# A change to a kernel

A Trainium2 kernel in Tile for eight cores. Each change is traced through the code before it is run; then its result is given, and at the end why.

## The inputs

From the reference program:

~~~python
kernel_name = 'mk_seq_preln_d1_jaxref_r8_8e1583'
~~~

The reference program's inputs, by name, type and shape, before any split over the cores:

~~~text
L0_attn_x: bfloat16 [16, 256, 128]
L0_attn_Wq: bfloat16 [128, 128]
L0_attn_bq: bfloat16 [128]
L0_attn_Wk: bfloat16 [128, 128]
L0_attn_bk: bfloat16 [128]
L0_attn_Wv: bfloat16 [128, 128]
L0_attn_bv: bfloat16 [128]
L0_attn_Wo: bfloat16 [128, 128]
L0_attn_bo: bfloat16 [128]
L0_ffn_Wg: bfloat16 [128, 8]
L0_ffn_Ws1: bfloat16 [128, 256]
L0_ffn_Ws3: bfloat16 [128, 256]
L0_ffn_Ws2: bfloat16 [256, 128]
L0_ffn_We1: bfloat16 [8, 128, 256]
L0_ffn_We3: bfloat16 [8, 128, 256]
L0_ffn_We2: bfloat16 [8, 256, 128]
~~~

## The kernel

This version passes the check below.

~~~python
import numpy as np
from concourse import mybir
BF = mybir.dt.bfloat16
HF = mybir.dt.float16
F32 = mybir.dt.float32
ACT = mybir.ActivationFunctionType
OP = mybir.AluOpType
ET = mybir.EngineType
AX = mybir.AxisListType
H, DH, S, D, FF, E = 16, 8, 256, 128, 256, 8
SCALE = 1.0 / float(np.sqrt(DH))
def input_shard_spec():
    return {"L0_attn_x": (("core_a", "core_b", "hbm"), None, None)}
def _constants():
    p = np.arange(128)
    t = np.arange(2)
    pos = np.concatenate([(2 * p[None, :] + t[:, None]).reshape(-1), np.arange(S)]).astype(np.float32)
    inv = (1.0 / 10000.0 ** (np.arange(0, DH, 2, dtype=np.float32) / DH)).astype(np.float32)
    pair = (p % 8) // 2
    freq = np.where(pair % 2 == 0, inv[0], inv[2]).astype(np.float32)
    ang = freq[:, None] * pos[None, :]
    sign = np.where(p % 2 == 0, -1.0, 1.0).astype(np.float32)
    mask = np.zeros((128, 4), np.float32)
    mask[p, (p % 32) // 8] = 1.0
    cs = [np.cos(ang), np.sin(ang) * sign[:, None]]
    return np.concatenate([np.eye(128, dtype=np.float32), mask] + [c[:, S * s:S * s + S] for s in range(2) for c in cs],
                          axis=1).astype(np.float16)
def kernel(tc, ins, outs):
    nc = tc.nc
    V, A, G, T, SP = nc.vector, nc.scalar, nc.gpsimd, nc.tensor, nc.sync
    x = ins["L0_attn_x"]
    out = outs[0]
    cb_d = nc.inline_tensor(_constants(), name="cb_tab")
    with tc.sbuf_pool(name="const", bufs=1) as cp, tc.sbuf_pool(name="work", bufs=2) as wp, \
            tc.psum_pool(name="pM", bufs=2) as pM, tc.psum_pool(name="pA", bufs=1) as pA:
        order_ = tc.manual_schedule(engines={ET.PE, ET.Activation, ET.DVE, ET.Pool, ET.SP})
        order_.__enter__()
        xs = cp.tile([128, 2, 2, 128], BF, name="xs")
        cb = cp.tile([128, 132], HF, name="cb")
        rope = [cp.tile([128, 2, 256], HF, name="rope%d" % s) for s in range(2)]
        W = {n: cp.tile([128, 128], BF, name="W" + n) for n in "qkvo"}
        brow = cp.tile([128, 4, 128], BF, name="brow")
        Wg = cp.tile([128, 8], BF, name="Wg")
        W1 = cp.tile([128, 9, 256], BF, name="W1")
        W3 = cp.tile([128, 9, 256], BF, name="W3")
        W2 = cp.tile([128, 9, 2, 128], BF, name="W2")
        W3s = cp.tile([128, 256], HF, name="W3s")
        def ldx(s):
            SP.dma_start(out=xs[:, s], in_=x[s, :, :].rearrange(("(p t) d -> p t d", "(t p) d -> p t d")[s], t=2))
        def ldw(n):
            SP.dma_start(out=W[n][:], in_=ins["L0_attn_W" + n][:, :])
        ldx(0)
        SP.dma_start(out=cb[:], in_=cb_d[:, 0:132])
        ldw("k")
        ldw("q")
        SP.dma_start(out=rope[0][:].rearrange("p a b -> p (a b)"), in_=cb_d[:, 132:644])
        ldw("v")
        ldx(1)
        ident = cb[:, 0:128]
        warm = cp.tile([128, 128], BF, name="warm")
        tiny = cp.tile([128, 4], F32, name="tiny")
        eps = cp.tile([128, 1], F32, name="eps")
        ones = cp.tile([128, 256], HF, name="ones")
        mhalf = cp.tile([128, 2], F32, name="mhalf")
        va = cp.tile([128, 2, 2, 16, 9], HF, name="va")
        mask = cp.tile([128, 4, 256], HF, name="mask")
        Wsw = {n: cp.tile([128, 128], BF, name="Wsw" + n) for n in "kq"}
        bsw = cp.tile([128, 2, 128], BF, name="bsw")
        G.memset(brow[:, 0:2], 0.0)
        V.memset(brow[:, 2:4], 0.0)
        for i, n in enumerate("kq"):
            G.dma_start(out=brow[0:1, i], in_=ins["L0_attn_b" + n][:].unsqueeze(0))
        SP.dma_start(out=brow[0:1, 2], in_=ins["L0_attn_bv"][:].unsqueeze(0))
        ldw("o")
        SP.dma_start(out=brow[0:1, 3], in_=ins["L0_attn_bo"][:].unsqueeze(0))
        SP.dma_start(out=rope[1][:].rearrange("p a b -> p (a b)"), in_=cb_d[:, 644:1156])
        SP.dma_start(out=Wg[:], in_=ins["L0_ffn_Wg"][:, :])
        SP.dma_start(out=W1[:, 8], in_=ins["L0_ffn_Ws1"][:, :])
        SP.dma_start(out=W3[:, 8], in_=ins["L0_ffn_Ws3"][:, :])
        SP.dma_start(out=W2[:, 8], in_=ins["L0_ffn_Ws2"][:, :].rearrange("(p c) d -> p c d", c=2))
        SP.dma_start(out=W1[:, 0:8], in_=ins["L0_ffn_We1"][:, :, :].rearrange("e d f -> d e f"))
        SP.dma_start(out=W3[:, 0:8], in_=ins["L0_ffn_We3"][:, :, :].rearrange("e d f -> d e f"))
        SP.dma_start(out=W2[:, 0:8], in_=ins["L0_ffn_We2"][:, :, :].rearrange("e (p c) d -> p e c d", c=2))
        V.memset(warm[:], 0.0)
        V.memset(tiny[:], 1.0)
        V.memset(eps[:], 1e-5)
        V.memset(bsw[:], 0.0)
        V.memset(ones[:], 1.0)
        V.memset(mhalf[:], -0.5)
        V.memset(va[:, :, :, :, 8], 1.0)
        A.activation(tiny[:, 2:3], tiny[:, 0:1], ACT.Sqrt)
        def swap_w(n, eng):
            d2 = Wsw[n][:].rearrange("p (a b) -> p a b", b=2)
            s2 = W[n][:].rearrange("p (a b) -> p a b", b=2)
            for b in range(2):
                eng.tensor_copy(d2[:, :, b], s2[:, :, 1 - b])
        bd = bsw[0:1].rearrange("p i (a b) -> p i a b", b=2)
        bs = brow[0:1, 0:2].rearrange("p i (a b) -> p i a b", b=2)
        for b in range(2):
            G.tensor_copy(bd[:, :, :, b], bs[:, :, :, 1 - b])
        swap_w("k", G)
        G.tensor_copy(mask[:], cb[:, 128:132].unsqueeze(2).to_broadcast([128, 4, 256]))
        def pm(name="pm"):
            return pM.tile([128, 512], F32, name="pm")
        warm4 = warm[:].unsqueeze(1).to_broadcast([128, 4, 128])
        gt = [cp.tile([128, 2, 16], F32, name="gt%d" % s) for s in range(2)]
        rp = [cp.tile([128, 2, 8], F32, name="rp%d" % s) for s in range(2)]
        def warmup(n):
            wps = pm()
            for _ in range(n):
                T.matmul(wps[:], warm[:], warm4, start=True, stop=True)
        warmup(6)
        acc = [pA.tile([128, 512], F32, name="acc%d" % s) for s in range(2)]
        xn = [cp.tile([128, 2, 128], HF, name="xn%d" % s) for s in range(2)]
        xnT = [cp.tile([128, 256], HF, name="xnT%d" % s) for s in range(2)]
        rot = {n: [cp.tile([128, 256], HF, name="rot%s%d" % (n, s)) for s in range(2)] for n in "kq"}
        qz = [cp.tile([128, 16, 256], HF, name="qz%d" % s) for s in range(2)]
        V.memset(qz[0][:, 0:4], 0.0)
        st2 = {}
        mv1 = [cp.tile([128, 2, 2], F32, name="mv1%d" % s) for s in range(2)]
        rs1 = [cp.tile([128, 2], F32, name="rs1%d" % s) for s in range(2)]
        def stats1(s):
            mv, rs = mv1[s], rs1[s]
            st = wp.tile([128, 2, 6], F32, name="st1")
            for t in range(2):
                V.bn_stats(st[:, t], xs[:, s, t])
            if s == 1:
                st2["st1"] = st
                return
            for t in range(2):
                V.bn_aggr(mv[:, t], st[:, t])
            if s == 0:
                sd = wp.tile([128, 2], F32, name="sd")
                A.activation(sd[:], mv[:, :, 1], ACT.Sqrt, bias=eps[:])
                A.activation(tiny[:, 3:4], tiny[:, 0:1], ACT.Exp)
                V.reciprocal(rs[:], sd[:])
        def aggr1(t):
            V.bn_aggr(mv1[1][:, t], st2["st1"][:, t])
        def rstd1():
            ve = wp.tile([128, 2], F32, name="ve")
            V.tensor_scalar(ve[:], mv1[1][:, :, 1], 1e-5, None, OP.add)
            G.tensor_tensor(rs1[1][:], ve[:], mhalf[:], OP.pow)
        def norm1(s):
            for t in range(2):
                V.tensor_scalar(xn[s][:, t], xs[:, s, t], mv1[s][:, t, 0:1], rs1[s][:, t:t + 1], OP.subtract, OP.mult)
        def trans(src, dst, eng=None):
            p = pm()
            pb = p[:].bitcast(HF)
            for t in range(2):
                T.transpose(pb[:, t * 128:(t + 1) * 128], src(t), ident)
            if eng is A:
                A.copy(dst[:], pb[:, 0:256])
            else:
                V.tensor_copy(dst[:], pb[:, 0:256])
        def xT(s):
            trans(lambda t: xn[s][:, t], xnT[s])
        pp = {}
        def proj_b(n):
            i = "kq".index(n)
            p = pp[n, 0] = acc[1 - i]
            T.matmul(p[:, 0:256], brow[:, i], ones[:], start=True, stop=False, skip_group_check=True)
        def proj_s(n):
            T.matmul(pp[n, 0][:, 256:512], bsw[:, "kq".index(n)], ones[:], start=False, stop=False,
                     skip_group_check=True)
        def proj_w(n, s):
            if s:
                pp[n, s] = pm()
            p = pp[n, s]
            T.matmul(p[:, 0:256], W[n][:], xnT[s][:], start=bool(s), stop=True, skip_group_check=True)
            T.matmul(p[:, 256:512], Wsw[n][:], xnT[s][:], start=False, stop=True, skip_group_check=True)
        bcol = cp.tile([128, 4], F32, name="bcol")
        bvc = cp.tile([128, 1], BF, name="bvc")
        bo2 = cp.tile([128, 128], HF, name="bo2")
        G.memset(bo2[:], 0.0)
        def bias_cols():
            p = pm()
            rows = [brow[:, 0], bsw[:, 0], brow[:, 1], bsw[:, 1], brow[:, 2]]
            for j, r in enumerate(rows):
                T.matmul(p[:, j:j + 1], r, ones[:, 0:1], start=(j == 0), stop=True, skip_group_check=True)
            V.tensor_copy(bcol[:], p[:, 0:4])
            V.tensor_copy(bvc[:], p[:, 4:5])
        def bias_out():
            p = pm()
            T.matmul(p[0:1, 0:128], bvc[:], W["o"][:], start=True, stop=False, skip_group_check=True)
            T.matmul(p[0:1, 0:128], ones[:, 0:1], brow[:, 3], start=False, stop=True, skip_group_check=True)
            V.tensor_copy(bo2[0:1], p[0:1, 0:128])
        rr = {}
        kc = cp.tile([128, 512], HF, name="kc")
        qc = cp.tile([128, 256], HF, name="qc")
        rr["q", 0] = cp.tile([128, 2, 256], HF, name="rq")
        def ropem(n, s, a, b):
            if (n, s) not in rr:
                rr[n, s] = wp.tile([128, 2, 256], HF, name="r")
            r = rr[n, s]
            if s:
                for h in range(2):
                    V.scalar_tensor_tensor(r[:, h, a:b], pp[n, s][:, 256 * h + a:256 * h + b],
                                           bcol[:, 2 * "kq".index(n) + h:2 * "kq".index(n) + h + 1],
                                           rope[s][:, h, a:b], OP.add, OP.mult)
                return
            pv_ = kc[:].rearrange("p (h c) -> p h c", h=2)
            V.tensor_tensor(r[:, :, a:b], pv_[:, :, a:b], rope[s][:, :, a:b], OP.mult)
        def ropea(n, s, a, b):
            r = rr[n, s]
            V.tensor_tensor(rot[n][s][:, a:b], r[:, 0, a:b], r[:, 1, a:b], OP.add)
        def qgroup(s, g, a=0, n=4, eng=None):
            r = slice(32 * g, 32 * g + 32)
            (eng or V).tensor_tensor(qz[s][r, 4 * g + a:4 * g + a + n],
                                     rot["q"][s][r].unsqueeze(1).to_broadcast([32, n, 256]), mask[r, a:a + n], OP.mult)
        def vproj(s, eng=None):
            p = pm()
            for t in range(2):
                o = p[:, t * 128:(t + 1) * 128]
                T.matmul(o, xnT[s][:, t * 128:(t + 1) * 128], W["v"][:], start=(t == 0), stop=True,
                         skip_group_check=True)
            (A.copy if eng is A else V.tensor_copy)(
                va[:, s, :, :, 0:8], p[:, 0:256].rearrange("p (t h e) -> p t h e", t=2, h=16))
        oT = [cp.tile([128, 256], HF, name="oT%d" % s) for s in range(2)]
        xn2T = [cp.tile([128, 256], HF, name="xn2T%d" % s) for s in range(2)]
        xw = [cp.tile([128, 8, 256], BF, name="xw%d" % s) for s in range(2)]
        o_ = [cp.tile([128, 2, 16, 8], HF, name="o%d" % s) for s in range(2)]
        xn2 = [cp.tile([128, 2, 128], HF, name="xn2%d" % s) for s in range(2)]
        w = [cp.tile([128, 2, 8], HF, name="w%d" % s) for s in range(2)]
        wT = [cp.tile([16, 128], HF, name="wT%d" % s) for s in range(2)]
        wd = [nc.dram_tensor("wd%d" % s, [16, 128], HF) for s in range(2)]
        wB = [cp.tile([128, 2, 8, 128], HF, name="wB%d" % s) for s in range(2)]
        outsb = cp.tile([128, 2, 2, 128], BF, name="outsb")
        ob0 = cp.tile([128, 258], BF, name="ob0")
        V.memset(ob0[:, 256:258], 1.0)
        every = [cp.tile([128, 8, n], BF, name="every%d" % i) for i, n in enumerate((258, 256))]
        pv = [acc[s][:, 0:288].rearrange("p (t h e) -> p t h e", t=2, h=16) for s in range(2)]
        rcs = [cp.tile([128, 2, 16], F32, name="rc%d" % s) for s in range(2)]
        okc = cp.tile([128, 2, 32], HF, name="okc")
        flag = cp.tile([1, 1], mybir.dt.int32, name="flag")
        def m_rec(s, src=None):
            V.reciprocal(rcs[s][:], (pv[s] if src is None else src)[:, :, :, 8])
        def m_check(s):
            rc = rcs[s][:].rearrange("p t h -> p (t h)")
            lo = wp.tile([128, 32], F32, name="lo")
            G.tensor_scalar(lo[:], rc, 1e18, None, OP.is_le)
            hi = wp.tile([128, 32], F32, name="hi")
            G.tensor_scalar(hi[:], rc, 1e-30, None, OP.is_ge)
            G.tensor_tensor(okc[:, s], lo[:], hi[:], OP.mult)
        okm = cp.tile([128, 1], HF, name="okm")
        def m_ok():
            V.tensor_reduce(okm[:], okc[:].rearrange("p s c -> p (s c)"), AX.X, OP.min)
        def m_ok2():
            p = pm()
            T.matmul(p[:, 0:1], ones[:, 0:128], okm[:], start=True, stop=True)
            V.tensor_scalar(ob0[:, 256:257], p[:, 0:1], 127.5, None, OP.is_ge)
        def m_flag():
            mn = wp.tile([1, 1], F32, name="mn")
            V.tensor_reduce(mn[:], every[0][0:1, :, 256], AX.X, OP.min)
            V.tensor_scalar(flag[:], mn[:], 0.5, None, OP.is_lt)
        def m_norm(s, src=None):
            rc = rcs[s]
            V.tensor_tensor(o_[s][:], (pv[s] if src is None else src)[:, :, :, 0:8], rc[:].unsqueeze(3).to_broadcast([128, 2, 16, 8]),
                            OP.mult)
        def m_oT(s, eng=None):
            trans(lambda t: o_[s][:, t].rearrange("p h e -> p (h e)"), oT[s], eng)
        y_ = {}
        def m_res():
            if "all" not in y_:
                y_["all"] = pA.tile([128, 2, 2, 128], F32, name="acc0")
            for s in range(2):
                y_[s] = y_["all"][:, s]
                for t in range(2):
                    T.matmul(y_[s][:, t], ident, xs[:, s, t], start=(s + t == 0), stop=False, skip_group_check=True)
                    T.matmul(y_[s][:, t], ones[:, 0:128], bo2[:], start=False, stop=False, skip_group_check=True)
        def m_wo(s):
            for t in range(2):
                T.matmul(y_[s][:, t], oT[s][:, t * 128:(t + 1) * 128], W["o"][:], start=False, stop=True,
                         skip_group_check=True)
        def m_stats(s, pool=True):
            p = y_[s].rearrange("p t d -> p (t d)")
            mv = wp.tile([128, 2, 2], F32, name="mv2")
            st = wp.tile([128, 2, 6], F32, name="st2")
            for t in range(2):
                V.bn_stats(st[:, t], p[:, t * 128:(t + 1) * 128])
            for t in range(2):
                V.bn_aggr(mv[:, t], st[:, t])
            ve = wp.tile([128, 2], F32, name="ve")
            (G if s and pool else V).tensor_scalar(ve[:], mv[:, :, 1], 1e-5, None, OP.add)
            rs = wp.tile([128, 2], F32, name="rs2")
            if pool:
                G.tensor_tensor(rs[:], ve[:], mhalf[:], OP.pow)
            else:
                sd = wp.tile([128, 2], F32, name="sd2")
                A.activation(sd[:], ve[:], ACT.Sqrt)
                V.reciprocal(rs[:], sd[:])
            st2["mv", s] = (mv, rs)
        def m_xn2(s):
            p = y_[s].rearrange("p t d -> p (t d)")
            mv, rs = st2["mv", s]
            if s == 1:
                nm = wp.tile([128, 2], F32, name="nm")
                V.scalar_tensor_tensor(nm[:], mv[:, :, 0], -1.0, rs[:], OP.mult, OP.mult)
                for t in range(2):
                    A.activation(xn2[s][:, t], p[:, t * 128:(t + 1) * 128], ACT.Identity, bias=nm[:, t:t + 1],
                                 scale=rs[:, t:t + 1])
                return
            for t in range(2):
                V.tensor_scalar(xn2[s][:, t], p[:, t * 128:(t + 1) * 128], mv[:, t, 0:1], rs[:, t:t + 1],
                                OP.subtract, OP.mult)
        def m_x2T(s, eng=None):
            trans(lambda t: xn2[s][:, t], xn2T[s], eng)
        nz = cp.tile([128, 8], BF, name="nz")
        G.memset(nz[:], 1e-20 / 128)
        def m_gate(s):
            pg = pm()
            for t in range(2):
                o = pg[:, t * 8:(t + 1) * 8]
                T.matmul(o, xn2T[s][:, t * 128:(t + 1) * 128], Wg[:], start=(t == 0), stop=(s == 0),
                         skip_group_check=True)
                if s == 1:
                    T.matmul(o, ones[:, 0:128], nz[:], start=False, stop=True, skip_group_check=True)
            st2["g", s] = pg
        def m_top2(s):
            m_top2a(s)
            m_top2b(s)
            m_top2c(s)
        def m_top2a(s):
            pg = st2["g", s]
            g8 = gt[s][:, :, 0:8]
            if s == 0:
                eg = wp.tile([128, 16], F32, name="eg")
                A.activation(eg[:], pg[:, 0:16], ACT.Exp, scale=-1.0)
                e1 = wp.tile([128, 16], F32, name="e1")
                V.tensor_scalar(e1[:], eg[:], 1.0, None, OP.add)
                V.reciprocal(g8, e1[:].rearrange("p (t e) -> p t e", t=2))
            else:
                sg = wp.tile([128, 16], F32, name="sg")
                A.activation(sg[:], pg[:, 0:16], ACT.Silu)
                rx = wp.tile([128, 16], F32, name="rx")
                V.reciprocal(rx[:], pg[:, 0:16])
                st2["x", s] = (sg, rx)
        def m_top2b(s):
            g8 = gt[s][:, :, 0:8]
            if s == 1:
                sg, rx = st2["x", s]
                V.tensor_tensor(g8, sg[:].rearrange("p (t e) -> p t e", t=2),
                                rx[:].rearrange("p (t e) -> p t e", t=2), OP.mult)
            m8 = wp.tile([128, 2, 8], F32, name="m8")
            for t in range(2):
                V.max(m8[:, t], gt[s][:, t, 0:8])
            st2["m", s] = m8
        def m_top2c(s):
            g8 = gt[s][:, :, 0:8]
            m8 = st2["m", s]
            V.tensor_copy(rp[s][:, :, 0:2], m8[:, :, 0:2])
            den = wp.tile([128, 2], F32, name="den")
            V.tensor_tensor(den[:], m8[:, :, 0], m8[:, :, 1], OP.add)
            rd = wp.tile([128, 2], F32, name="rd")
            V.reciprocal(rd[:], den[:])
            rep = wp.tile([128, 2, 16], F32, name="rep")
            for t in range(2):
                V.match_replace(rep[:, t], rp[s][:, t], gt[s][:, t], 0.0)
            df = wp.tile([128, 2, 8], F32, name="df")
            V.tensor_tensor(df[:], g8, rep[:, :, 0:8], OP.subtract)
            V.scalar_tensor_tensor(w[s][:], df[:], 1.0 / 3.0, rd[:].unsqueeze(2).to_broadcast([128, 2, 8]),
                                   OP.mult, OP.mult)
        def m_wT(s):
            p = pm()
            pb = p[:].bitcast(HF)
            T.transpose(pb[0:16, 0:128], w[s][:].rearrange("p t e -> p (t e)"), ident)
            V.tensor_copy(wT[s][:], pb[0:16, 0:128])
            SP.dma_start(out=wd[s][:, :], in_=wT[s][:])
            for t in (0, 1) if s == 0 else (1,):
                SP.dma_start(out=wB[s][:, t, 4:8].rearrange("p e n -> p (e n)"),
                             in_=wd[s][8 * t + 4:8 * t + 8, :].flatten().unsqueeze(0).to_broadcast([128, 512]))
        def x_pool(s, e0, e1, eng, ts=(0, 1)):
            for t in ts:
                eng.tensor_tensor(xw[s][:, e0:e1, t * 128:(t + 1) * 128], wB[s][:, t, e0:e1],
                                  xn2T[s][:, t * 128:(t + 1) * 128].unsqueeze(1).to_broadcast([128, e1 - e0, 128]),
                                  OP.mult)
        def m_xw(s, ep):
            pw = (pM if ep == 0 else pA).tile([128, 2, 256], F32, name="pm" if ep == 0 else "acc1")
            for ei in range(2):
                for t in range(2):
                    e = 2 * ep + ei
                    T.matmul(pw[:, ei, t * 128:(t + 1) * 128], w[s][:, t, e:e + 1].to_broadcast([128, 128]),
                             ident, start=True, stop=True, skip_group_check=True)
            V.tensor_tensor(xw[s][:, 2 * ep:2 * ep + 2], pw[:],
                            xn2T[s][:].unsqueeze(1).to_broadcast([128, 2, 256]), OP.mult)
        def m_xq(s, t, e0):
            pw = (pM if e0 == 0 else pA).tile([128, 4, 128], F32, name="pm" if e0 == 0 else "acc1")
            for ei in range(4):
                T.matmul(pw[:, ei], w[s][:, t, e0 + ei:e0 + ei + 1].to_broadcast([128, 128]), ident,
                         start=True, stop=True, skip_group_check=True)
            n = slice(t * 128, (t + 1) * 128)
            V.tensor_tensor(xw[s][:, e0:e0 + 4, n], pw[:], xn2T[s][:, n].unsqueeze(1).to_broadcast([128, 4, 128]),
                            OP.mult)
        stats1(0)
        norm1(0)
        proj_b("k")
        proj_b("q")
        warmup(1)
        xT(0)
        swap_w("q", V)
        G.memset(qz[0][:, 4:8], 0.0)
        stats1(1)
        G.memset(qz[0][:, 8:12], 0.0)
        proj_s("k")
        qsw = pm()
        T.matmul(qsw[:, 0:256], bsw[:, 1], ones[:], start=True, stop=False, skip_group_check=True)
        T.matmul(pp["q", 0][:, 0:256], W["q"][:], xnT[0][:], start=False, stop=True, skip_group_check=True)
        T.matmul(qsw[:, 0:256], Wsw["q"][:], xnT[0][:], start=False, stop=True, skip_group_check=True)
        proj_w("k", 0)
        A.copy(qc[:], qsw[:, 0:256])
        for a in (0, 128):
            A.copy(kc[:].rearrange("p (h c) -> p h c", h=2)[:, :, a:a + 128],
                   pp["k", 0][:].rearrange("p (h c) -> p h c", h=2)[:, :, a:a + 128])
        V.tensor_tensor(rr["q", 0][:, 0], pp["q", 0][:, 0:256], rope[0][:, 0], OP.mult)
        aggr1(0)
        V.tensor_tensor(rr["q", 0][:, 1], qc[:], rope[0][:, 1], OP.mult)
        ropea("q", 0, 0, 256)
        ropem("k", 0, 0, 128)
        ropea("k", 0, 0, 128)
        qgroup(0, 0, 0, 2)
        aggr1(1)
        rstd1()
        G.memset(qz[0][:, 12:16], 0.0)
        for g in range(4):
            G.memset(qz[1][:, 4 * g:4 * g + 4], 0.0)
        for s in range(2):
            for i in range(8):
                G.memset(gt[s][:, :, 8 + i:9 + i], -1.0 - i)
                if i < 6:
                    G.memset(rp[s][:, :, 2 + i:3 + i], -1.0 - i)
        G.tensor_scalar(W3s[:], W3[:, 8], 1.0 / 3.0, 0.0, OP.mult, OP.add)
        qgroup(0, 0, 2, 2)
        ropem("k", 0, 128, 256)
        ropea("k", 0, 128, 256)
        qgroup(0, 1)
        norm1(1)
        qgroup(0, 2)
        vproj(0, A)
        warmup(5)
        units = [(s, kt, list(range(4 * g, 4 * g + 4))) for s in range(2) for g in range(4) for kt in range(2)]
        with tc.psum_pool(name="pS", bufs=1) as pS:
            ps_ = {}
            wide = (5, 6, 13, 15)
            pe_ = {}
            def score(i, a):
                s, kt, hs = units[i]
                b = (2 * i + a) % 4
                if i not in wide:
                    ps_[i, a] = pS.tile([128, 2, 256], F32, name="ps%d" % b, offset=2048 * b)[:]
                elif a == 0:
                    pair = pS.tile([128, 2, 2, 256], F32, name="pw%d" % b, offset=2048 * b)
                    ps_[i, 0], ps_[i, 1], ps_[i, 2] = pair[:, 0], pair[:, 1], pair[:]
                h = hs[2 * a]
                T.matmul(ps_[i, a], rot["k"][s][:, kt * 128:(kt + 1) * 128], qz[s][:, h:h + 2], start=True, stop=True)
            def expo(i, a):
                if a == 0:
                    pe_[i] = wp.tile([128, 4, 256], BF, name="pe", bufs=3)
                if i not in wide:
                    A.activation(pe_[i][:, 2 * a:2 * a + 2], ps_[i, a], ACT.Exp, scale=SCALE)
                elif a == 1:
                    A.activation(pe_[i][:].rearrange("p (b h) q -> p b h q", h=2), ps_[i, 2], ACT.Exp, scale=SCALE)
            def pvmm(i):
                s, kt, hs = units[i]
                for a, h in enumerate(hs):
                    for qt in range(2):
                        T.matmul(pv[s][:, qt, h], pe_[i][:, a, qt * 128:(qt + 1) * 128],
                                 va[:, s, kt, h], start=(i % 8 == 0 and a + qt == 0),
                                 stop=(kt == 1), skip_group_check=True)
            between_exp = {14: [lambda: m_top2a(0)]}
            between_score = {7: [lambda: pvmm(7)], 13: [lambda: m_gate(0)]}
            after_score = {
                8: [lambda: m_oT(0)],
                9: [lambda: m_wo(0), lambda: m_stats(0)],
                12: [lambda: m_x2T(0)],
            }
            extra = {
                0: [lambda: xT(1), bias_cols, lambda: qgroup(0, 3)],
                1: [lambda: proj_w("k", 1), lambda: ropem("k", 1, 0, 256), lambda: ropea("k", 1, 0, 256)],
                2: [lambda: proj_w("q", 1), lambda: ropem("q", 1, 0, 256), lambda: ropea("q", 1, 0, 256)],
                3: [lambda: vproj(1), lambda: qgroup(1, 0), lambda: qgroup(1, 2, eng=G)],
                4: [bias_out, lambda: qgroup(1, 1)],
                7: [lambda: m_rec(0), lambda: m_norm(0)],
                8: [m_res, lambda: qgroup(1, 3)],
                9: [lambda: m_check(0)],
                10: [lambda: m_xn2(0)],
                14: [lambda: m_top2b(0), lambda: m_top2c(0), lambda: warmup(2)],
            }
            def run(fs):
                for f in fs or ():
                    f()
            for a in range(2):
                score(0, a)
            for a in range(2):
                score(1, a)
            for i in range(16):
                expo(i, 0)
                run(between_exp.get(i))
                expo(i, 1)
                if i + 2 < 16:
                    score(i + 2, 0)
                run(between_score.get(i))
                if i + 2 < 16:
                    score(i + 2, 1)
                run(after_score.get(i))
                if i != 7:
                    pvmm(i)
                run(extra.get(i))
        A.activation(tiny[:, 2:3], tiny[:, 0:1], ACT.Silu)
        order = [(0, 0, 256, (e,)) for e in (8, 0, 1, 2, 3, 4, 5, 6, 7)]
        order += [(1, 0, 256, (8,))]
        for t in range(2):
            order += [(1, t * 128, 128, es) for es in ((0, 1), (2, 3), (4, 5), (6, 7))]
        NU = len(order)
        h1_, h3_, h_, hs_ = {}, {}, {}, {}
        with tc.psum_pool(name="pH", bufs=2) as pH:
            def fill(i, Wt, src, p):
                s, n0, nt, es = order[i]
                v = p[:, 0:len(es) * 2 * nt].rearrange("p (e c n) -> p e c n", e=len(es), c=2)
                for ei, e in enumerate(es):
                    for c in range(2):
                        wt = W3s[:] if e == 8 and Wt is W3 else Wt[:, e]
                        T.matmul(v[:, ei, c], wt.rearrange("p (m c) -> p c m", c=2)[:, c],
                                 src(s, e)[:, n0:n0 + nt], start=True, stop=True, skip_group_check=True)
            def fill1(i):
                if i not in h1_:
                    h1_[i] = pH.tile([128, 512], F32, name="h1")
                fill(i, W1, lambda s, e: xn2T[s], h1_[i])
            def fill3(i):
                if i not in h3_:
                    h3_[i] = pm() if i in (16, 17) else pH.tile([128, 512], F32, name="h3")
                fill(i, W3, lambda s, e: xn2T[s] if e == 8 else xw[s][:, e], h3_[i])
            sl_ = {}
            def silu(i):
                s, n0, nt, es = order[i]
                n = len(es) * 2 * nt
                sl_[i] = []
                parts = 2 if i == NU - 1 else 1
                for j in range(parts):
                    c = slice(j * n // parts, (j + 1) * n // parts)
                    sl = wp.tile([128, 512], BF, name="sl", bufs=6)
                    A.activation(sl[:, c], h1_[i][:, c], ACT.Silu)
                    sl_[i].append((c, sl))
            def act(i, copy=True):
                s, n0, nt, es = order[i]
                n = len(es) * 2 * nt
                if i not in sl_:
                    silu(i)
                if i not in hs_:
                    hs_[i] = wp.tile([128, 512], BF, name="h", bufs=5)
                h = hs_[i]
                src = h3_[i]
                if copy and i in (1, 5, 6, 8, 9, 10, 11, 12, 13, 14):
                    src = wp.tile([128, 512], BF, name="h3c", bufs=3)
                    A.copy(src[:, 0:n], h3_[i][:, 0:n])
                for c, sl in sl_[i]:
                    V.tensor_tensor(h[:, c], src[:, c], sl[:, c], OP.mult)
                h_[i] = h[:, 0:n].rearrange("p (e c n) -> p e c n", e=len(es), c=2)
            def ymm(i):
                s, n0, nt, es = order[i]
                for t in range(nt // 128):
                    tt = n0 // 128 + t
                    for ei, e in enumerate(es):
                        for c in range(2):
                            T.matmul(y_[s][:, tt], h_[i][:, ei, c, t * 128:(t + 1) * 128], W2[:, e, c],
                                     start=False, stop=(e == 7 and c == 1), skip_group_check=True)
            late = []
            def send(k):
                s, t0, nt = ((0, 0, 2), (1, 0, 1), (1, 1, 1))[k]
                ob = ob0[:] if k == 0 else outsb[:, 1, t0]
                last = A.copy(ob[:, 0:128 * nt].rearrange("p (t d) -> p t d", t=nt), y_[s][:, t0:t0 + nt])
                dst = every[0][:] if k == 0 else every[1][64 * t0:64 * t0 + 64]
                pat = "R p f -> S p R f" if k == 0 else "R (q u) f -> S q R (u f)"
                with tc.collective(replica_groups=[list(range(8))], shared_outs=[dst], sems=1) as cc:
                    (recv,) = cc.sems
                    inc = cc.remote_dma_broadcast_einops(dst, ob, remote_sem=recv, repeat=pat, sizes=None if k == 0 else {"u": 2})
                    cc.wait_inc(recv, inc, acquire=[dst])
                o = out[:, :, :].rearrange("(r s) (p t) d -> s p r (t d)", s=2, t=2)[s]
                if k:
                    o = o[64 * t0:64 * t0 + 64]
                late.append((o, dst[:, :, 0:256]))
                if k != 1:
                    for o, src in late:
                        st = SP.dma_start(out=o, in_=src)
                        if k == 2:
                            tc.add_manual_dep(
                                st.ins, last.ins.name,
                                mybir.DependencyInfo(mybir.DependencyClass.Sync, mybir.DependencyReason.DATA),
                                reason="stores follow the last broadcast")
                    late.clear()
            hb = {
                0: [lambda: m_stats(1)],
                1: [lambda: m_xw(0, 1), lambda: m_xn2(1), lambda: m_x2T(1, A), lambda: m_gate(1)],
                4: [lambda: m_top2a(1), lambda: m_top2b(1)],
                5: [lambda: m_top2c(1), m_ok],
                6: [m_ok2],
                8: [lambda: m_xq(1, 0, 0)],
                9: [lambda: send(0), lambda: m_xq(1, 0, 4)],
                10: [lambda: m_xq(1, 1, 0)],
                11: [lambda: m_xq(1, 1, 4)],
                14: [lambda: send(1)],
            }
            fill1(0)
            silu(0)
            m_rec(1)
            m_norm(1)
            m_wT(0)
            m_xw(0, 0)
            fill3(0)
            m_oT(1, A)
            fill1(1)
            fill3(1)
            m_wo(1)
            order_.__exit__(None, None, None)
            order_ = tc.manual_schedule(engines={ET.Pool, ET.SP, ET.DVE})
            order_.__enter__()
            def pool_early():
                m_check(1)
                x_pool(0, 4, 6, G)
                x_pool(0, 6, 8, G)
            hb[1].append(pool_early)
            def safe_attention():
                for s in range(2):
                    acc_ = pm()
                    pvx = acc_[:, 0:288].rearrange("p (t h e) -> p t h e", t=2, h=16)
                    for h in range(16):
                        for qt in range(2):
                            p = pm()
                            T.matmul(p[:, 0:256], qz[s][:, h, qt * 128:(qt + 1) * 128], rot["k"][s][:],
                                     start=True, stop=True, skip_group_check=True)
                            mx = wp.tile([128, 1], F32, name="mx")
                            V.tensor_reduce(mx[:], p[:, 0:256], AX.X, OP.max)
                            nx = wp.tile([128, 1], F32, name="nx")
                            V.tensor_scalar(nx[:], mx[:], -SCALE, None, OP.mult)
                            pr = wp.tile([128, 256], HF, name="pr")
                            A.activation(pr[:], p[:, 0:256], ACT.Exp, scale=SCALE, bias=nx[:])
                            pb = p[:, 256:512].bitcast(HF)
                            for kt in range(2):
                                T.transpose(pb[:, kt * 128:(kt + 1) * 128], pr[:, kt * 128:(kt + 1) * 128], ident)
                            pt = wp.tile([128, 256], HF, name="pt")
                            V.tensor_copy(pt[:], pb[:, 0:256])
                            for kt in range(2):
                                T.matmul(pvx[:, qt, h], pt[:, kt * 128:(kt + 1) * 128], va[:, s, kt, h],
                                         start=(h + qt + kt == 0), stop=(kt == 1), skip_group_check=True)
                    m_rec(s, pvx)
                    m_norm(s, pvx)
                    m_oT(s)
            def redo():
                warmup(60)
                safe_attention()
                m_res()
                for s in range(2):
                    m_wo(s)
                for s in range(2):
                    m_stats(s, pool=False)
                    m_xn2(s)
                    m_x2T(s)
                    m_gate(s)
                    m_top2(s)
                    for ep in range(4):
                        m_xw(s, ep)
                for d in (h1_, h3_, hs_, sl_):
                    d.clear()
                for i in range(NU):
                    fill1(i)
                    fill3(i)
                    act(i, copy=False)
                    ymm(i)
                again = cp.tile([128, 8, 512], BF, name="again")
                V.tensor_copy(outsb[:], y_["all"][:])
                with tc.collective(replica_groups=[list(range(8))], shared_outs=[again[:]], sems=1) as cc:
                    (recv,) = cc.sems
                    inc = cc.remote_dma_broadcast_einops(
                        again[:], outsb[:].rearrange("p s t d -> p (s t d)"), remote_sem=recv,
                        repeat="R p f -> S p R f")
                    cc.wait_inc(recv, inc, acquire=[again[:]])
                o = out[:, :, :].rearrange("(r s) (p t) d -> s p r (t d)", s=2, t=2)[0]
                SP.dma_start(out=o, in_=again[:, :, 0:256])
                for t in range(2):
                    o = out[:, :, :].rearrange("(r s) (t p) d -> s t p r d", s=2, t=2)[1, t]
                    SP.dma_start(out=o, in_=again[:, :, 256 + 128 * t:384 + 128 * t])
            for i in range(NU):
                act(i)
                if i > 0 and i != NU - 3:
                    ymm(i - 1)
                if i + 2 < NU:
                    fill1(i + 2)
                if i == NU - 3:
                    ymm(i - 1)
                for f in hb.get(i, ()):
                    f()
                if i + 2 < NU:
                    fill3(i + 2)
            ymm(NU - 1)
            send(2)
            m_flag()
            rv = nc.values_load(flag[:], min_val=0, max_val=1)
            with tc.If(rv > 0):
                redo()
        order_.__exit__(None, None, None)
~~~

## The check

Each version is built for the chip and then run in the instruction-level simulator with its race detector on. The run must end, and the outputs must be finite and agree with the reference within bounds. A version can fail by a data race, a semaphore race, a deadlock, NaN or inf, wrong values, a read of memory that it has not written, or a refusal by the build. The simulator fills memory that was never written with NaN and refuses most reads of bytes that still belong to an earlier tile. Tile gives a tile its slot at its first write; tiles of one tag take their slots in the order in which the code first writes them, while other ready work may be reordered; a deadlock over slots is found when the kernel is built.

## Change 1, to the kernel above

~~~diff
--- before.py
+++ after.py
@@ -413,12 +413,12 @@
         V.tensor_tensor(rr["q", 0][:, 0], pp["q", 0][:, 0:256], rope[0][:, 0], OP.mult)
         aggr1(0)
         V.tensor_tensor(rr["q", 0][:, 1], qc[:], rope[0][:, 1], OP.mult)
+        aggr1(1)
         ropea("q", 0, 0, 256)
         ropem("k", 0, 0, 128)
+        rstd1()
         ropea("k", 0, 0, 128)
         qgroup(0, 0, 0, 2)
-        aggr1(1)
-        rstd1()
         G.memset(qz[0][:, 12:16], 0.0)
         for g in range(4):
             G.memset(qz[1][:, 4 * g:4 * g + 4], 0.0)
@@ -439,7 +439,7 @@
         units = [(s, kt, list(range(4 * g, 4 * g + 4))) for s in range(2) for g in range(4) for kt in range(2)]
         with tc.psum_pool(name="pS", bufs=1) as pS:
             ps_ = {}
-            wide = (5, 6, 13, 15)
+            wide = (5, 6, 9, 11, 13, 15)
             pe_ = {}
             def score(i, a):
                 s, kt, hs = units[i]
@@ -465,7 +465,7 @@
                         T.matmul(pv[s][:, qt, h], pe_[i][:, a, qt * 128:(qt + 1) * 128],
                                  va[:, s, kt, h], start=(i % 8 == 0 and a + qt == 0),
                                  stop=(kt == 1), skip_group_check=True)
-            between_exp = {14: [lambda: m_top2a(0)]}
+            before_exp = {15: [lambda: m_top2a(0)]}
             between_score = {7: [lambda: pvmm(7)], 13: [lambda: m_gate(0)]}
             after_score = {
                 8: [lambda: m_oT(0)],
@@ -492,8 +492,8 @@
             for a in range(2):
                 score(1, a)
             for i in range(16):
+                run(before_exp.get(i))
                 expo(i, 0)
-                run(between_exp.get(i))
                 expo(i, 1)
                 if i + 2 < 16:
                     score(i + 2, 0)
~~~

### Trace

1. The diff, in order.
 - Hunk 1: `aggr1(1)` moves ahead of `ropea("q", 0, 0, 256)`, and `rstd1()` ahead of `ropea("k", 0, 0, 128)`. It touches `mv1[1]`, `st1`, `ve`, `rs1[1]`.
 - Hunk 2: `wide` gains 9 and 11. It touches pool `pS`, tags `pw2`, `ps2`, `ps3`, offset 4096.
 - Hunk 3: `between_exp = {14: [m_top2a(0)]}` becomes `before_exp = {15: [m_top2a(0)]}`. It touches `pg`, `eg`, `e1`, `gt[0][:, :, 0:8]`.
 - Hunk 4: `run(before_exp.get(i))` precedes `expo(i, 0)`, and the old call between the exps goes.

2. Hunk 1. Does `aggr1(1)` read statistics already made? `stats1(1)` runs earlier, after `swap_w("q", V)`, writes `st[:, t]` for both t, and stores it in `st2["st1"]`. `rstd1` reads `mv1[1][:, :, 1]`, both columns written by `aggr1(0)` and `aggr1(1)`, both now above it. On Pool, the `pow` still comes before `G.memset(qz[0][:, 12:16], 0.0)`. The consumer `norm1(1)` is far below. Tile adds the waits between Vector and Pool. This closes.

3. Hunk 2, space. For i = 9, b = 18 % 4 = 2, offset 4096; for i = 11, b = 22 % 4 = 2, offset 4096. The pair `[128, 2, 2, 256]` F32 is 4096 bytes, so it covers bytes 4096 to 8191, two banks. Units 5, 13 and 15 already use the same range. Each matmul writes 512 fp32 values, one 2 KiB bank, as the Trainium skill's PSUM page requires.

4. Hunk 2, waits. Could `score(9, 0)` wait on something behind it? It is issued in trip 7 after `expo(7, 0)` and `expo(7, 1)`, the readers of unit 7's `ps2` and `ps3`. Between its halves comes `pvmm(7)`, which needs only those exps. In trip 9, `expo(9, 0)` only creates `pe_[9]` and `expo(9, 1)` reads both banks; both scores were issued two trips earlier. `score(11, 0)` follows `expo(9, 1)`, and `score(13, 0)` follows `expo(11, 1)`, so every old pair has its reader issued first. No cycle forms. The ScalarE read of `ps_[i, 2]` fills `pe_[i]` with 4 heads in the same order as two narrow ones.

5. Hunk 3, the producer. `m_top2a(0)` reads `pg` from `m_gate(0)`, issued inside trip 13 by `between_score`, and `pg` is held in `st2["g", 0]`. One `pm` tile, from `warmup(2)` in `extra[14]`, is now taken between. With `bufs=2` it falls on the slot of `m_x2T(0)`, whose reader has been issued. `pg` survives to trip 15.

6. Hunk 3, the consumers. Who writes `gt[0][:, :, 0:8]` before it is read? The unchanged table holds `14: [lambda: m_top2b(0), lambda: m_top2c(0), lambda: warmup(2)]`, and `run(extra.get(i))` closes trip i. By hand:
 - Trip 13: `before_exp.get(13)` is None; `m_gate(0)` runs.
 - Trip 14: `before_exp.get(14)` is None; `expo(14, 0)`, `expo(14, 1)`, `pvmm(14)`, then `m_top2b(0)` and `m_top2c(0)`.
 - Trip 15: `m_top2a(0)` runs, then `expo(15, 0)`.
 Therefore `m_top2b(0)` issues `V.max(m8[:, t], gt[s][:, t, 0:8])` one trip before `V.reciprocal(g8, ...)`, which is the first write of columns 0:8.

7. Is there any earlier write to those columns? The Pool loop does `G.memset(gt[s][:, :, 8 + i:9 + i], -1.0 - i)` for i = 0..7, which is columns 8 to 15 only. `gt` is a `bufs=1` tile of the const pool and has no other writer. Columns 0 to 7 are never written when `V.max` reads them. Tile draws dependencies in traced order, so the later reciprocal is ordered after the read rather than before it; the Vector queue is also held in program order by `manual_schedule`.

8. Consequences. The bytes hold the NaN fill; `m8`, `den`, `rd`, `rep`, `df` and `w[0]` all derive from them, and `w[0]` feeds `m_wT(0)` and `m_xw(0, ...)`, hence the outputs. `m_top2a(0)` arrives too late, as nothing recomputes `w[0]` outside `redo`.

9. Weighing. Steps 2 to 5 give no fault. Step 6 is certain on every schedule. The first event is the read of unwritten bytes of `gt[0]` by `V.max`; NaN values are its later effect. The forecast is a failure as a read of memory never written, with NaN as the nearest alternative label.

Verdict before the run: it reads memory that it has not written, or goes out of bounds (chance of passing: 2 in 100).

### Result

The version read memory that it had not written, or went out of bounds.

~~~text
concourse.bass_interp.WorkerFailure: Worker process crashed during simulation: 1 (exit code 1), 2 (exit code 1), 3 (exit code 1), 4 (exit code 1), 5 (exit code 1), 6 (exit code 1), 7 (exit code 1), 8 (exit code 1)
Worker 1 raised RuntimeError: Attempt to read data for sbuf tensor gt0_167 (id: 30) accessed memory that's uninitialized
(The other workers' errors are in this exception's `raised`, and on stderr.)
~~~

## Trying a fix

Step 6 found this fault: the message's `gt0_167` is `gt[0]`, read by the `V.max` of `m_top2b(0)` in trip 14 before trip 15 writes its columns 0:8. The repair moves both consumers to `extra[15]`, after `m_top2a(0)`, leaving `before_exp` as changed.

~~~diff
--- before.py
+++ after.py
@@ -483,5 +483,6 @@
                 9: [lambda: m_check(0)],
                 10: [lambda: m_xn2(0)],
-                14: [lambda: m_top2b(0), lambda: m_top2c(0), lambda: warmup(2)],
+                14: [lambda: warmup(2)],
+                15: [lambda: m_top2b(0), lambda: m_top2c(0)],
             }
             def run(fs):
~~~

Trip 15 now writes `gt[0]` columns 0:8 first, then `V.max` reads them, and `w[0]` is complete before `m_wT(0)` and `m_xw(0, 0)`. The moved calls take no PSUM tile. `warmup(2)` takes the slot of `m_x2T(0)`, and `m_wT(0)` reuses that of `pg` after its exp. The new wide pairs at 9 and 11 follow the readers of units 7 and 9. A pass is likely; a hidden second fault is the remaining risk. Chance of passing: 93 in 100.

The patched version passed the check.

The run confirms the cure on the simulator; the patched version was not run on a chip. All four hunks stay, and `m_top2a(0)` remains at the head of trip 15. What is given up is the consumers' place in trip 14: `m_top2b(0)` and `m_top2c(0)` are now traced after `pvmm(15)`. Changing the key of `before_exp` to 14 would likely do too, but would take back the move to trip 15. No run tested hunks 1 and 2 alone.

## Why change 1 failed

The rule comes from the code and the message: dependencies follow traced order, so a write traced after a read cannot feed it. In the passing kernel `between_exp = {14: [lambda: m_top2a(0)]}` ran before `extra[14]`, which protected the readers. A chip would be harmed too (not run): `w[0]` would be built from whatever the tile held, and nothing outside `redo`, whose flag does not test it, recomputes it.

The trace in hindsight. The forecast was right, by the right cause. Step 6 decided it by running trips 13 to 15 by hand; step 7 closed the escape by showing that the memsets leave the eight gate columns unwritten. Step 8's NaN chain was not run, since the simulator stopped at the read. The doubts of steps 2 to 5 are settled for the check by the patched version, which keeps the moved `aggr1(1)` and `rstd1()`, the wider `wide` with 9 and 11, and the gate's `pg` read in trip 15.

To carry over. When one part of a split routine moves to another trip or table, list every table entry that calls the remaining parts, and run the trips by hand to see that the part that first writes the shared tile is still traced before those that read it.
